# A change to a kernel

A Trainium2 kernel in Tile for eight cores. Each change is traced through the code before it is run; then its result is given, and at the end why.

## The inputs

From the reference program:

~~~python
kernel_name = 'mk_early_fusion_d1_tok_img1024_r4_28f49a'
~~~

The reference program's inputs, by name, type and shape, before any split over the cores:

~~~text
x: bfloat16 [8, 1024, 256, 4]
txt: bfloat16 [8, 32, 256]
L0_tok_conv_w: bfloat16 [1024, 4]
L0_tok_conv_b: bfloat16 [1024]
L0_tok_read: bfloat16 [4]
L0_attn_Wq: bfloat16 [256, 256]
L0_attn_bq: bfloat16 [256]
L0_attn_Wk: bfloat16 [256, 256]
L0_attn_bk: bfloat16 [256]
L0_attn_Wv: bfloat16 [256, 256]
L0_attn_bv: bfloat16 [256]
L0_attn_Wo: bfloat16 [256, 256]
L0_attn_bo: bfloat16 [256]
L0_attn_m: bfloat16 [16]
L0_ffn_Wg: bfloat16 [8, 256]
L0_ffn_W1: bfloat16 [8, 256, 1024]
L0_ffn_b1: bfloat16 [8, 1024]
L0_ffn_W2: bfloat16 [8, 1024, 256]
L0_ffn_b2: bfloat16 [8, 256]
~~~

## The kernel

This version passes the check below.

~~~python
import numpy as np
import ml_dtypes
import concourse.bass as bass
import concourse.tile as tile
from concourse import mybir
from concourse.libnrt import (
    TRN2_NUM_CORES_PER_NODE,
    PhysicalAddress,
    get_dma_mask_from_physical,
    logical_to_physical_core_id,
)
from concourse.kernels.custom_comms.operand import DstId, remote_transfer
BF = mybir.dt.bfloat16
F32 = mybir.dt.float32
F16 = mybir.dt.float16
U16 = mybir.dt.uint16
U32 = mybir.dt.uint32
I32 = mybir.dt.int32
A = mybir.AluOpType
AF = mybir.ActivationFunctionType
AX = mybir.AxisListType
ET = mybir.EngineType
CAP = 320
CAPS = 336
YN = 1104 + CAPS
CAPG = 2218.0
NE = 8
GROUPS = [list(range(0, 4)), list(range(4, 9))]
NODE = TRN2_NUM_CORES_PER_NODE
def input_shard_spec():
    b = ("core_a", "core_b", "hbm")
    return {"x": (b, None, None, None), "txt": (b, None, None)}
def rank0_sends(node_id_4):
    phys = [logical_to_physical_core_id(lg, node_id_4, trn_type="TRN2") for lg in range(NODE)]
    progs = {}
    for lg, ps in enumerate(phys):
        dst = phys[lg - lg % 8]
        progs[ps] = (lg % 8, dst, get_dma_mask_from_physical(ps, dst))
    return tuple(progs[p] for p in range(NODE))
def kernel(tc, ins, outs):
    nc = tc.nc
    V, S_, G, T = nc.vector, nc.scalar, nc.gpsimd, nc.tensor
    out = outs[0]
    ins = {k: v[tuple(slice(None) for _ in v.shape)] for k, v in ins.items()}
    p = np.arange(128)
    cbh = {}
    parts = []
    def add(name, a):
        cbh[name] = (sum(q.shape[1] for q in parts), a.shape[1])
        parts.append(np.asarray(a, np.float32))
    add("ident", np.eye(128))
    add("mask32", (p[:, None] // 4 == np.arange(32)[None]))
    add("m4", (p[:, None] % 4 == np.arange(4)[None]))
    na0 = sum(q.shape[1] for q in parts)
    add("blk16", (p[:, None] // 16 == p[None] // 16))
    add("tri", (p[:, None] < p[None]))
    add("ones", np.ones((128, 128)))
    add("ecaps", np.tile(CAPS * np.arange(8.0), (128, 1)))
    cb_np = np.concatenate(parts, 1).astype(ml_dtypes.bfloat16)
    cbl = dict(cbh)
    cbh.clear()
    parts.clear()
    add("iota16", np.tile(np.arange(16.0), (128, 1)))
    add("iota8", np.tile(np.arange(8.0), (128, 1)))
    add("rsel", (p[:, None] % 16 == p[None] % 16))
    add("m8", (p[:, None] // 16 == np.arange(8)[None]))
    add("tokid", (p[:, None] + 128.0 * np.arange(5)[None]) * ((p[:, None] < 32) | (np.arange(5)[None] < 4)))
    add("lt8", np.tile((np.arange(8)[None] < np.arange(8)[:, None]).reshape(1, 64), (128, 1)))
    add("ones1", np.ones((128, 128)))
    cf_np = np.concatenate(parts, 1).astype(np.float32)
    cfl = dict(cbh)
    ch_np = np.tile(16.0 * np.arange(NE * CAPS // 16), (128, 1)).astype(np.float16)
    ch_d = nc.inline_tensor(ch_np, name="ch")
    cb_d = nc.inline_tensor(cb_np, name="cb")
    cf_d = nc.inline_tensor(cf_np, name="cf")
    same = rank0_sends(0) == rank0_sends(1)
    inc_all = sum(bin(m).count("1") for r, d, m in rank0_sends(0)[:8] if r != 0)
    from contextlib import ExitStack
    with ExitStack() as st:
        cst = st.enter_context(tc.sbuf_pool(name="cst", bufs=1))
        wk = st.enter_context(tc.sbuf_pool(name="wk", bufs=2))
        pa = tc.sbuf_pool(name="pa", bufs=1)
        pa_ = pa.__enter__()
        xd = ins["x"].rearrange("b t d v -> (b t) (d v)").rearrange("(i p) c -> p i c", p=128)
        xall = pa_.tile([128, 8, 1024], BF, name="xall")
        zw = cst.tile([128, 512], BF, name="zw")
        V.memset(zw[:], 0.0)
        cb = cst.tile([128, cb_np.shape[1]], BF, name="cb")
        cvs = pa_.tile([8, 640], BF, name="cvs")
        iota16a = cst.tile([128, NE * CAPS // 16], F16, name="iota16a")
        rd = pa_.tile([128, 4], BF, name="rd")
        cf = cst.tile([128, cf_np.shape[1]], F32, name="cf")
        wqkv = pa_.tile([128, 2, 768], BF, name="wqkv")
        wo = cst.tile([128, 2, 256], BF, name="wo")
        brow = cst.tile([1, 1024], BF, name="brow")
        onesr = cst.tile([1, 512], BF, name="onesr")
        mrow = cst.tile([128, 16], BF, name="mrow")
        stg = pa_.tile([98, 128], BF, name="stg")
        txt = pa_.tile([32, 256], BF, name="txt")
        w1 = cst.tile([128, NE, 2, 1024], BF, name="w1")
        w2 = cst.tile([128, NE, 8, 256], BF, name="w2")
        S_.dma_start(cvs[:, 0:512], ins["L0_tok_conv_w"].rearrange("(k p) j -> k (p j)", k=8))
        S_.dma_start(cb[:, 0:na0], cb_d[:, 0:na0])
        G.dma_start(rd[:], ins["L0_tok_read"].partition_broadcast(128))
        for i in (0, 1):
            nc.sync.dma_start(xall[:, i, :], xd[:, i, :])
        S_.dma_start(cvs[:, 512:640], ins["L0_tok_conv_b"].rearrange("(k p) -> k p", k=8))
        G.dma_start(txt[:], ins["txt"].rearrange("b t d -> (b t) d"))
        G.dma_start(mrow[:], ins["L0_attn_m"].partition_broadcast(128))
        G.dma_start(cb[:, na0:], cb_d[:, na0:])
        G.dma_start(cf[:], cf_d[:])
        G.dma_start(iota16a[:], ch_d[:])
        nc.sync.dma_start(xall[:, 2:4, :], xd[:, 2:4, :])
        for j, n in enumerate(("L0_attn_Wk", "L0_attn_Wv", "L0_attn_Wq")):
            nc.sync.dma_start(wqkv[:, :, j * 256 : (j + 1) * 256], ins[n].rearrange("(c p) f -> p c f", p=128))
        for i in (4, 6):
            nc.sync.dma_start(xall[:, i : i + 2, :], xd[:, i : i + 2, :])
        for j, n in enumerate(("L0_attn_bk", "L0_attn_bv", "L0_attn_bo", "L0_attn_bq")):
            nc.sync.dma_start(brow[:, j * 256 : (j + 1) * 256], ins[n].unsqueeze(0))
        nc.sync.dma_start(wo[:], ins["L0_attn_Wo"].rearrange("(c p) f -> p c f", p=128))
        nc.sync.dma_start(stg[0:64, :], ins["L0_ffn_b1"].rearrange("e (m p) -> (e m) p", p=128))
        nc.sync.dma_start(stg[64:80, :], ins["L0_ffn_b2"].rearrange("e (m p) -> (e m) p", p=128))
        nc.sync.dma_start(stg[80:82, :], ins["L0_attn_bq"].rearrange("(m p) -> m p", p=128))
        nc.sync.dma_start(stg[82:98, :], ins["L0_ffn_Wg"].rearrange("e (m p) -> (e m) p", p=128))
        for e in range(NE):
            nc.sync.dma_start(w1[:, e], ins["L0_ffn_W1"][e].rearrange("(c p) h -> p c h", p=128))
            nc.sync.dma_start(w2[:, e], ins["L0_ffn_W2"][e].rearrange("(m p) d -> p m d", p=128))
        V.memset(onesr[:], 1.0)
        def cbs(n):
            o, w = cbl[n]
            return cb[:, o : o + w]
        def cfs(n):
            o, w = cfl[n]
            return cf[:, o : o + w]
        ident = cbs("ident")
        ones = cbs("ones")
        h = cst.tile([128, 9, 256], F32, name="h")
        h2 = h
        hnT = pa_.tile([128, 2, 1056], BF, name="hnT")
        qhT = cst.tile([128, 2, 1056], BF, name="qhT")
        recv = cst.tile([128, 7, 9, 256], BF, name="recv")
        xT = pa_.tile([128, 8, 1028], BF, name="xT")
        V.memset(xT[:, :, 0:4], 0.0)
        psA = tc.psum_pool(name="psA", bufs=1)
        pp = psA.__enter__()
        st.enter_context(tc.manual_schedule())
        kvb = pp.tile([128, 512], F32, name="kvb")
        kvacc = kvb[:, 0:256].rearrange("p (a b) -> p a b", a=2)
        def warm(n, N=512):
            for _ in range(n):
                T.matmul(kvb[:, 0:N], lhsT=zw[:, 0:128], rhs=zw[:, 0:N], start=True, stop=True)
        warm(10)
        cvp = pp.tile([128, 5, 8], BF, tag="misc", name="misc", bufs=1)
        for j in range(5):
            src = cvs[:, 0:512].rearrange("k (p j) -> k p j", j=4)[:, :, j] if j < 4 else cvs[:, 512:640]
            T.transpose(cvp[:, j, :], src, ident[0:8, 0:8])
        rp = cst.tile([128, 4], F32, name="rp")
        V.tensor_tensor(rp[:], rd[:], cbs("m4"), op=A.mult)
        readp = cst.tile([128, 1], F32, name="readp")
        V.tensor_reduce(readp[:], rp[:], axis=AX.X, op=A.add)
        cwr = pa_.tile([128, 8, 4], F32, name="cwr")
        V.tensor_scalar(cwr[:], cvp[:, 0:4, :].rearrange("p j k -> p k j"), readp[:], None, op0=A.mult)
        Sm = pa_.tile([128, 32, 32], BF, name="Sm")
        for q, eng in ((0, V), (1, G)):
            eng.tensor_tensor(
                Sm[:, q * 16 : q * 16 + 16, :],
                cbs("mask32").unsqueeze(1).to_broadcast([128, 16, 32]),
                cwr[:, q * 4 : q * 4 + 4, :].rearrange("p k j -> p (k j)").unsqueeze(2).to_broadcast([128, 16, 32]),
                op=A.mult,
            )
        warm(12)
        cbT = cst.tile([128, 8], BF, name="cbT")
        V.tensor_copy(cbT[:], cvp[:, 4, :])
        mrd = pa_.tile([128, 32], BF, name="mrd")
        V.tensor_scalar(mrd[:], cbs("mask32"), readp[:], None, op0=A.mult)
        hbp = pp.tile([128, 256], F32, tag="hp", name="hp", bufs=2)
        for k in range(8):
            T.matmul(hbp[:, k * 32 : k * 32 + 32], lhsT=cbT[:, k : k + 1].to_broadcast([128, 128]), rhs=mrd[:], start=True, stop=True)
        hb = pa_.tile([128, 256], F32, name="hb")
        V.tensor_copy(hb[:], hbp[:])
        cvals = cst.tile([128, 6], F32, name="cvals")
        for j, v in enumerate((float(np.e), 1056.0, -0.5, 1e-5, 1e-30)):
            V.memset(cvals[:, j : j + 1], v)
        ec, c1056, cmh, ceps, ctiny = (cvals[:, j : j + 1] for j in range(5))
        mm = cst.tile([128, 2, 8], F32, name="mm")
        V.tensor_tensor(mm[:], mrow[:].rearrange("p (a b) -> p a b", a=2), cfs("m8").unsqueeze(1).to_broadcast([128, 2, 8]), op=A.mult)
        sc = cst.tile([128, 2], F32, name="sc")
        V.tensor_reduce(sc[:], mm[:], axis=AX.X, op=A.add)
        V.tensor_scalar(sc[:], sc[:], -1.0, 80.0, op0=A.mult, op1=A.min)
        G.tensor_tensor(sc[:], ec.to_broadcast([128, 2]), sc[:], op=A.pow)
        V.tensor_scalar(sc[:], sc[:], 1.0, None, op0=A.add)
        V.reciprocal(sc[:], sc[:])
        V.tensor_scalar(sc[:], sc[:], -1.0, None, op0=A.mult)
        G.tensor_tensor(sc[:], c1056.to_broadcast([128, 2]), sc[:], op=A.pow)
        rep16 = cst.tile([16, 128], F16, name="rep16")
        V.tensor_copy(rep16[:], cfs("rsel")[0:16, :])
        def layernorm(src, dst, P, act, eng):
            bs = wk.tile([128, 6], F32, name="bs", bufs=4)
            V.bn_stats(bs[0:P, :], src)
            mv = wk.tile([128, 2], F32, name="mv", bufs=4)
            V.bn_aggr(mv[0:P, :], bs[0:P, :])
            rs = wk.tile([128, 1], F32, name="rs", bufs=4)
            if act:
                S_.activation(rs[0:P, :], mv[0:P, 1:2], AF.Abs_reciprocal_sqrt, bias=ceps[0:P])
            else:
                V.tensor_scalar(rs[0:P, :], mv[0:P, 1:2], 1e-5, None, op0=A.add)
                G.tensor_tensor(rs[0:P, :], rs[0:P, :], cmh[0:P], op=A.pow)
            if eng is S_:
                nm = wk.tile([128, 1], F32, name="nm", bufs=4)
                V.scalar_tensor_tensor(nm[0:P, :], mv[0:P, 0:1], -1.0, rs[0:P, :], op0=A.mult, op1=A.mult)
                S_.activation(dst, src, AF.Identity, bias=nm[0:P, :], scale=rs[0:P, :])
            else:
                eng.tensor_scalar(dst, src, mv[0:P, 0:1], rs[0:P, :], op0=A.subtract, op1=A.mult)
        G.memset(recv[:].rearrange("p a b c -> p (a b c)").bitcast(U32), 0)
        dact = cst.tile([128, 1], F32, name="dact")
        T.matmul(kvb[:, 0:256], lhsT=zw[0:1, 0:128], rhs=zw[0:1, 0:256], start=True, stop=False, skip_group_check=True)
        G.tensor_copy(h[0:32, 8, :], txt[:])
        def late_prep():
            stp = pp.tile([128, 98], BF, tag="misc", name="misc", bufs=1)
            T.transpose(stp[:], stg[:], ident[0:98, 0:98])
            bT = cst.tile([128, 82], F32, name="bT")
            V.tensor_copy(bT[:], stp[:, 0:82])
            wgT = cst.tile([128, 8, 2], BF, name="wgT")
            V.tensor_copy(wgT[:].rearrange("p e c -> p (e c)"), stp[:, 82:98])
            return bT, wgT
        def tile_a(i):
            P = 128 if i < 8 else 32
            t0 = i * 128
            if i < 8:
                tp = pp.tile([128, 8, 128], BF, tag="tp", name="tp", bufs=2)
                for k in range(8):
                    T.transpose(tp[:, k, :], xall[:, i, k * 128 : k * 128 + 128], ident)
                S_.activation(xT[:, 0:4, 3 + t0 : 131 + t0], tp[:, 0:4, :], AF.Copy)
                V.tensor_copy(xT[:, 4:8, 3 + t0 : 131 + t0], tp[:, 4:8, :])
                yield
                hp = pp.tile([128, 256], F32, tag="hp", name="hp", bufs=2)
                for k in range(8):
                    for j in range(4):
                        T.matmul(hp[:, k * 32 : k * 32 + 32], lhsT=xT[:, k, t0 + j : t0 + j + 128], rhs=Sm[:, k * 4 + j, :], start=j == 0, stop=j == 3)
                V.tensor_tensor(h[:, i, :], hp[:], hb[:], op=A.add)
            else:
                G.tensor_copy(h[0:32, 8, :], txt[:])
            hn = wk.tile([128, 256], BF, name="hn")
            layernorm(h[0:P, i, :], hn[0:P, :], P, True, G if i < 6 else V)
            yield
            tp = pp.tile([128, 2, 128], BF, tag="misc", name="misc", bufs=1)
            for c in range(2):
                T.transpose(tp[:, c, 0:P], hn[0:P, c * 128 : c * 128 + 128], ident[0:P, 0:P])
            S_.activation(hnT[:, :, t0 : t0 + P], tp[:, :, 0:P], AF.Copy)
            yield
            kv = pp.tile([128, 512], F32, tag="kv", name="kv", bufs=2)
            T.matmul(kv[0:P, :], lhsT=ones[0:1, 0:P], rhs=brow[:, 0:512], start=True, stop=False)
            for c in range(2):
                T.matmul(kv[0:P, :], lhsT=hnT[:, c, t0 : t0 + P], rhs=wqkv[:, c, 0:512], start=False, stop=c == 1)
            sq = pa_.tile([128, 256], BF, name="sq", bufs=2)
            S_.activation(sq[0:P, :], kv[0:P, 0:256], AF.Square)
            ssq = wk.tile([128, 16], F32, name="ssq")
            V.tensor_reduce(ssq[0:P, :], sq[0:P, :].rearrange("p (a b) -> p a b", b=16), axis=AX.X, op=A.add)
            inv = wk.tile([128, 16], F32, name="inv")
            V.tensor_scalar(ssq[0:P, :], ssq[0:P, :], 1e-24, None, op0=A.max)
            S_.activation(inv[0:P, :], ssq[0:P, :], AF.Abs_reciprocal_sqrt)
            vv = pa_.tile([128, 256], BF, name="vv", bufs=2)
            S_.activation(vv[0:P, :], kv[0:P, 256:512], AF.Copy)
            yield
            kh = pa_.tile([128, 256], BF, name="kh", bufs=2)
            V.tensor_tensor(
                kh[0:P, :].rearrange("p (a b) -> p a b", b=16),
                kv[0:P, 0:256].rearrange("p (a b) -> p a b", b=16),
                inv[0:P, :].unsqueeze(2).to_broadcast([P, 16, 16]),
                op=A.mult,
            )
            yield
            for c in range(2):
                T.matmul(kvacc[:, c, :], lhsT=vv[0:P, c * 128 : c * 128 + 128], rhs=kh[0:P, c * 128 : c * 128 + 128],
                         start=False, stop=i == 7 and c == 1, skip_group_check=True)
        def q_block(t0, N):
            for f in range(2):
                qp = pp.tile([128, 512], F32, tag="tp", name="qp", bufs=2)
                T.matmul(qp[:, 0:N], lhsT=brow[:, 768 + f * 128 : 896 + f * 128], rhs=onesr[:, 0:N], start=True, stop=False)
                for c in range(2):
                    T.matmul(qp[:, 0:N], lhsT=wqkv[:, c, 512 + f * 128 : 640 + f * 128], rhs=hnT[:, c, t0 : t0 + N], start=False, stop=c == 1)
                sq = pa_.tile([128, 512], BF, name="sqq", bufs=2)
                S_.activation(sq[:, 0:N], qp[:, 0:N], AF.Square)
                yield
                sp = pp.tile([128, 512], F32, tag="hp", name="sp", bufs=2)
                T.matmul(sp[:, 0:N], lhsT=cbs("blk16"), rhs=sq[:, 0:N], start=True, stop=True)
                iv = pa_.tile([128, 512], F32, name="iv", bufs=2)
                S_.activation(iv[:, 0:N], sp[:, 0:N], AF.Abs_reciprocal_sqrt, bias=ctiny)
                V.scalar_tensor_tensor(qhT[:, f, t0 : t0 + N], iv[:, 0:N], 1e12, qp[:, 0:N], op0=A.min, op1=A.mult)
                yield
        def prep_gen():
            yield
            yield
            yield
            prep["bT"], prep["wgT"] = late_prep()
        prep = {}
        chains = [(0, tile_a(8), 0)] if False else []
        starts = [(i, tile_a(i)) for i in range(8)]
        starts.append((2, tile_a(8)))
        starts.append((9, q_block(0, 512)))
        starts.append((11, q_block(512, 512)))
        starts.append((12, q_block(1024, 32)))
        starts.append((5, prep_gen()))
        starts.sort(key=lambda t: t[0])
        live, tick = [], 0
        while starts or live:
            while starts and starts[0][0] <= tick:
                live.append(starts.pop(0)[1])
            for gen in list(live):
                try:
                    next(gen)
                except StopIteration:
                    live.remove(gen)
            tick += 1
        bT, wgT = prep["bT"], prep["wgT"]
        b1T, b2T = bT[:, 0:64], bT[:, 64:80]
        kvm = pa_.tile([128, 2, 128], BF, name="kvm")
        for c in range(2):
            V.scalar_tensor_tensor(kvm[:, c, :], kvacc[:, c, :], sc[:, c : c + 1], cbs("blk16"), op0=A.mult, op1=A.mult)
        M = cst.tile([128, 2, 256], BF, name="M")
        for c in range(2):
            mp = pp.tile([128, 256], F32, tag="hp", name="hp", bufs=2)
            T.matmul(mp[:], lhsT=kvm[:, c, :], rhs=wo[:, c, :], start=True, stop=True)
            V.tensor_copy(M[:, c, :], mp[:])
        psA.__exit__(None, None, None)
        pa.__exit__(None, None, None)
        pd = st.enter_context(tc.sbuf_pool(name="pd", bufs=1, reuse_waits="tile"))
        ps = st.enter_context(tc.psum_pool(name="psB", bufs=1, reuse_waits="tile"))
        cnt_all = cst.tile([1, 8, 16], F32, name="cnt_all")
        cc = st.enter_context(tc.collective(replica_groups=[list(range(8))], shared_outs=[recv[:], cnt_all[:]], sems=3))
        ys = []
        yps = []
        for k in range(2):
            y = pd.tile([128, YN], U32, name=f"y{k}")
            G.memset(y[:], 0)
            ys.append(y)
            yp = ps.tile([128, 512], F32, name=f"yp{k}")
            T.matmul(yp[:], lhsT=zw[0:1, 0:128], rhs=zw[0:1, 0:512], start=True, stop=True)
            yps.append(yp)
        def misc(shape, dt):
            return ps.tile(shape, dt, tag="misc", name="misc", bufs=2)
        def group(g):
            tiles = GROUPS[g]
            nt = len(tiles)
            ntok = sum(128 if i < 8 else 32 for i in tiles)
            d = dict(g=g, tiles=tiles, nt=nt, ntok=ntok, nb=2 * nt)
            hn2T = pd.tile([128, 576], U32, tag="hn2T", name="hn2T", bufs=2)
            mk = lambda n, shape, dt: d.__setitem__(n, pd.tile(shape, dt, name=f"{n}{g}"))
            d["hn2T"] = hn2T
            mk("lg", [128, nt, 8], F32)
            mk("mx", [128, nt, 8], F32)
            mk("ix", [128, nt, 8], U32)
            mk("oh", [128, 2, nt + 1, 8], BF)
            mk("idx", [128, NE * CAPS // 16 + 2], U16)
            mk("cidx", [128, 2 * nt * 8 + 8], U16)
            G.memset(d["oh"][:, :, nt, :], 0.0)
            G.memset(d["idx"][:, NE * CAPS // 16 :], 0)
            G.memset(d["cidx"][:, 2 * nt * 8 :], 0)
            if 8 in tiles:
                G.memset(d["lg"][:, nt - 1, :], 0.0)
                G.memset(d["mx"][:, nt - 1, :], 0.0)
                G.memset(d["ix"][:, nt - 1, :], 1000)
            return d
        def tile_b(d, ti):
            i = d["tiles"][ti]
            hb16 = d["hn2T"][:].bitcast(BF).rearrange("p (t c) -> p t c", c=2)
            lg, mx, ix = d["lg"], d["mx"], d["ix"]
            P = 128 if i < 8 else 32
            t0 = i * 128
            ap = misc([128, 256], F32)
            T.matmul(ap[0:P, :], lhsT=ones[0:1, 0:P], rhs=brow[:, 512:768], start=True, stop=False)
            for c in range(2):
                T.matmul(ap[0:P, :], lhsT=qhT[:, c, t0 : t0 + P], rhs=M[:, c, :], start=False, stop=c == 1)
            V.tensor_tensor(h2[0:P, i, :], ap[0:P, :], h[0:P, i, :], op=A.add)
            hn = wk.tile([128, 256], BF, name="hn")
            layernorm(h2[0:P, i, :], hn[0:P, :], P, True, S_ if ti % 2 else V)
            yield
            tp = misc([128, 2, 128], BF)
            for c in range(2):
                T.transpose(tp[:, c, 0:P], hn[0:P, c * 128 : c * 128 + 128], ident[0:P, 0:P])
            S_.activation(hb16[:, ti * 128 : ti * 128 + P, :], tp[:, :, 0:P].rearrange("p c t -> p t c"), AF.Copy)
            yield
            lp = misc([128, 8], F32)
            for c in range(2):
                T.matmul(lp[0:P, :], lhsT=hb16[:, ti * 128 : ti * 128 + P, c], rhs=wgT[:, :, c], start=c == 0, stop=c == 1)
            V.tensor_copy(lg[0:P, ti, :], lp[0:P, :])
            V.max(mx[0:P, ti, :], lg[0:P, ti, :])
            V.max_index(ix[0:P, ti, :], mx[0:P, ti, :], lg[0:P, ti, :])
        def phase_c(d):
            g, nt, nb = d["g"], d["nt"], d["nb"]
            n2 = nb + 2
            lg, mx, oh = d["lg"], d["mx"], d["oh"]
            pt = lambda shape, dt, n: pd.tile(shape, dt, name=f"{n}{g}")
            bc4 = lambda ap, k: ap.unsqueeze(1).unsqueeze(1).to_broadcast([128, 2, nt, k])
            ei = pt([128, 2, nt], F32, "ei")
            V.tensor_copy(ei[:], d["ix"][:, :, 0:2].rearrange("p i c -> p c i"))
            V.tensor_tensor(oh[:, :, 0:nt, :], bc4(cfs("iota8"), 8), ei[:].unsqueeze(3).to_broadcast([128, 2, nt, 8]), op=A.is_equal)
            yield
            ohf = oh[:].rearrange("p c i e -> p (c i) e")
            pq = misc([128, n2, 8], F32)
            T.matmul(pq[:].rearrange("p b e -> p (b e)"), lhsT=cbs("tri"), rhs=ohf.rearrange("p b e -> p (b e)"), start=True, stop=False, skip_group_check=True)
            real = [b for b in range(n2) if b % (nt + 1) != nt]
            for b in real:
                T.matmul(pq[:, b + 1 :, :], lhsT=ones, rhs=ohf[:, b, :].unsqueeze(1).to_broadcast([128, n2 - 1 - b, 8]), start=False, stop=False, skip_group_check=True)
            for c in range(2):
                T.matmul(pq[:, c * (nt + 1) : c * (nt + 1) + nt, :], lhsT=ones[0:1, :], rhs=cbs("ecaps")[0:1, :].unsqueeze(1).to_broadcast([1, nt, 8]),
                         start=False, stop=c == 1, skip_group_check=True)
            ecap = pt([128, 2, nt], F32, "ecap")
            V.tensor_scalar(ecap[:], ei[:], float(CAPS), float(CAP), op0=A.mult, op1=A.add)
            yield
            sel = pt([128, n2, 8], F32, "sel")
            V.tensor_tensor(sel[:], pq[:], ohf, op=A.mult)
            psel = pt([128, 2, nt + 1], F32, "psel")
            V.tensor_reduce(psel[:].rearrange("p c i -> p (c i)"), sel[:], axis=AX.X, op=A.add)
            sraw = psel[:, :, 0:nt]
            sli = pt([128, 2, nt], I32, "sli")
            V.tensor_tensor(sli[:], sraw, ecap[:], op=A.min)
            lo = pt([128, 2, nt], I32, "lo")
            V.tensor_scalar(lo[:], sli[:], 15, None, op0=A.bitwise_and)
            hi = pt([128, 2, nt], F32, "hi")
            V.tensor_tensor(hi[:], sli[:], lo[:], op=A.subtract)
            ohb = pt([128, 2, nt, 16], F16, "ohb")
            V.tensor_tensor(ohb[:], bc4(cfs("iota16"), 16), lo[:].unsqueeze(3).to_broadcast([128, 2, nt, 16]), op=A.is_equal)
            V.tensor_tensor(ohb[:], ohb[:], cfs("tokid")[:, 0:nt].unsqueeze(1).unsqueeze(3).to_broadcast([128, 2, nt, 16]), op=A.mult)
            na = NE * CAPS // 16
            ohas = []
            for b in range(nb):
                oha = pd.tile([128, na], F16, tag="oha", name="oha", bufs=10)
                (G if b % 4 == 3 else V).tensor_scalar(oha[:], iota16a[:], hi[:, b // nt, b % nt : b % nt + 1], None, op0=A.is_equal)
                ohas.append(oha)
            pos = pt([128, n2, 8], F32, "pos")
            V.tensor_copy(pos[:], pq[:])
            ne = pt([128, 8], I32, "ne")
            V.tensor_scalar(ne[:], pos[:, n2 - 1, :], 1.0, float(CAP), op0=A.max, op1=A.min)
            yield
            ip = misc([16, na], F32)
            for b in range(nb):
                T.matmul(ip[:], lhsT=ohb[:, b // nt, b % nt, :], rhs=ohas[b][:], start=b == 0, stop=b == nb - 1)
            i16 = pt([16, na], F16, "i16")
            S_.activation(i16[:], ip[:], AF.Copy)
            yield
            ip2 = misc([128, na], F32)
            T.matmul(ip2[:], lhsT=rep16[:], rhs=i16[:], start=True, stop=True)
            idx = d["idx"]
            V.tensor_scalar(idx[:, 0:na], ip2[:], float(d["ntok"] - 1), None, op0=A.min)
            xs = pd.tile([128, NE * CAPS], U32, tag="xs", name="xs", bufs=2)
            for k in range(4):
                a0 = k * 2 * CAPS // 16
                G.indirect_copy(xs[:, k * 2 * CAPS : (k + 1) * 2 * CAPS], d["hn2T"][:, 0 : d["ntok"]], idx[:, a0 : a0 + 2 * CAPS // 16 + 1], True)
            d.update(xs=xs, pos=pos, ne=ne)
            yield
            olt = pt([128, 2, nt, 8], BF, "olt")
            V.tensor_tensor(olt[:], ei[:].unsqueeze(3).to_broadcast([128, 2, nt, 8]), bc4(cfs("iota8"), 8), op=A.is_lt)
            yield
            of = misc([128, 8], F32)
            for b in range(nb):
                T.matmul(of[:], lhsT=ones, rhs=olt[:, b // nt, b % nt, :], start=b == 0, stop=b == nb - 1)
            off = pt([128, 8], I32, "off")
            V.tensor_copy(off[:], of[:])
            d["off"] = off
            offd = pt([128, 8], F32, "offd")
            V.tensor_tensor(offd[:], of[:], cbs("ecaps"), op=A.subtract)
            yield
            e2 = pt([128, nt, 9], F32, "e2")
            V.tensor_tensor(e2[:, :, 0:8], lg[:], mx[:, :, 0:1].to_broadcast([128, nt, 8]), op=A.subtract)
            V.tensor_tensor(e2[:, :, 8], mx[:, :, 1], mx[:, :, 0], op=A.subtract)
            th = pt([128, nt, 9], F32, "th")
            S_.activation(th[:], e2[:], AF.Tanh, scale=0.5)
            dn = pt([128, nt, 9], F32, "dn")
            V.tensor_scalar(dn[:], th[:], -1.0, 1.0, op0=A.mult, op1=A.add)
            V.reciprocal(dn[:], dn[:])
            V.scalar_tensor_tensor(th[:], th[:], 1.0, dn[:], op0=A.add, op1=A.mult)
            z = pt([128, nt], F32, "z")
            V.tensor_reduce(z[:], th[:, :, 0:8], axis=AX.X, op=A.add)
            gt = pt([128, 2, nt], F32, "gt")
            V.reciprocal(gt[:, 0, :], z[:])
            V.tensor_tensor(gt[:, 1, :], gt[:, 0, :], th[:, :, 8], op=A.mult)
            yield
            p2 = pt([128, 2, nt], F32, "p2")
            V.scalar_tensor_tensor(p2[:], ei[:], -float(CAPS), sraw, op0=A.mult, op1=A.add)
            ov = pt([128, 2, nt], F32, "ov")
            V.tensor_scalar(ov[:], p2[:], float(CAP), 1e6, op0=A.is_ge, op1=A.mult)
            osel = pt([128, 2, nt, 8], F32, "osel")
            V.tensor_tensor(osel[:], oh[:, :, 0:nt, :], bc4(offd[:], 8), op=A.mult)
            cs = pt([128, 2, nt], F32, "cs")
            V.tensor_reduce(cs[:], osel[:], axis=AX.X, op=A.add)
            V.tensor_tensor(cs[:], cs[:], sraw, op=A.add)
            yield
            rsx = pt([128, nb, 8], F32, "rsx")
            V.tensor_tensor(rsx[:], cfs("m8").unsqueeze(1).to_broadcast([128, nb, 8]),
                            cs[:].rearrange("p c i -> p (c i)").unsqueeze(2).to_broadcast([128, nb, 8]), op=A.mult)
            yield
            cp = misc([128, nb * 8], F32)
            T.matmul(cp[:], lhsT=cfs("rsel"), rhs=rsx[:].rearrange("p b a -> p (b a)"), start=True, stop=True)
            V.tensor_scalar(d["cidx"][:, 0 : nb * 8], cp[:], 1103.0, None, op0=A.min)
            d.update(p2=p2, gt=gt, ov=ov)
        def drops(ds):
            tots = []
            for d in ds:
                nt = d["nt"]
                tots.append((d["pos"][:, nt, :], d["pos"][:, 2 * nt + 1, :]))
            (a0, a), (b0, b) = tots
            cnt = cst.tile([128, 2, 8], F32, name="cnt")
            g1 = cst.tile([128, 8], F32, name="g1c1")
            V.tensor_tensor(g1[:], a, a0, op=A.subtract)
            g2 = cst.tile([128, 8], F32, name="g2c1")
            V.tensor_tensor(g2[:], b, b0, op=A.subtract)
            V.tensor_tensor(cnt[:, 0, :], a0, b0, op=A.add)
            V.tensor_tensor(cnt[:, 1, :], g1[:], g2[:], op=A.add)
            inc = cc.remote_dma_broadcast_einops(cnt_all[:], cnt[0:1].rearrange("p c e -> p (c e)"), remote_sem=cc.sems[0], repeat="R p f -> S p R f")
            cc.wait_inc(cc.sems[0], inc, acquire=[cnt_all[:]])
            for _ in range(14):
                yield
            cps = misc([128, 128], F32)
            T.matmul(cps[:], lhsT=cfs("ones1")[0:1, :], rhs=cnt_all[:].rearrange("p r f -> p (r f)"), start=True, stop=True)
            ca = cst.tile([128, 8, 2, 8], F32, name="ca")
            V.tensor_copy(ca[:].rearrange("p r c e -> p (r c e)"), cps[:])
            yield
            pid = V.partition_id()
            ltm = cst.tile([128, 8], F32, name="ltm")
            V.tensor_copy(ltm[:], cfs("lt8")[:, bass.ds(pid * 8, 8)])
            cm = cst.tile([128, 8, 2, 8], F32, name="cm")
            V.tensor_tensor(cm[:].rearrange("p r c e -> p r (c e)"), ca[:].rearrange("p r c e -> p r (c e)"), ltm[:].unsqueeze(2).to_broadcast([128, 8, 16]), op=A.mult)
            base = cst.tile([128, 2, 8], F32, name="base")
            V.tensor_reduce(base[:].rearrange("p c e -> p (c e)"), cm[:].rearrange("p r c e -> p (c e) r"), axis=AX.X, op=A.add)
            t0 = cst.tile([128, 8], F32, name="tall0")
            V.tensor_reduce(t0[:], ca[:, :, 0, :].rearrange("p r e -> p e r"), axis=AX.X, op=A.add)
            V.tensor_tensor(base[:, 1, :], base[:, 1, :], t0[:], op=A.add)
            yield
            for k, d in enumerate(ds):
                nt = d["nt"]
                adj = cst.tile([128, 2, 8], F32, name=f"adj{k}")
                V.tensor_tensor(adj[:, 1, :], base[:, 1, :], (a0, b0)[k], op=A.subtract)
                if k == 0:
                    V.tensor_copy(adj[:, 0, :], base[:, 0, :])
                else:
                    V.tensor_tensor(adj[:, 0, :], base[:, 0, :], a0, op=A.add)
                    V.tensor_tensor(adj[:, 1, :], adj[:, 1, :], g1[:], op=A.add)
                sl = cst.tile([128, 2, nt, 8], F32, name=f"sl{k}")
                V.tensor_tensor(sl[:], d["oh"][:, :, 0:nt, :], adj[:].unsqueeze(2).to_broadcast([128, 2, nt, 8]), op=A.mult)
                rk = cst.tile([128, 2, nt], F32, name=f"rk{k}")
                V.tensor_reduce(rk[:], sl[:], axis=AX.X, op=A.add)
                V.tensor_tensor(rk[:], rk[:], d["p2"][:], op=A.add)
                V.tensor_tensor(rk[:], rk[:], d["ov"][:], op=A.add)
                V.scalar_tensor_tensor(d["gt"][:], rk[:], CAPG, d["gt"][:], op0=A.is_lt, op1=A.mult)
                yield
        def ffn(d):
            g = d["g"]
            xs = d["xs"][:].bitcast(BF).rearrange("p (s c) -> p s c", c=2)
            yb = ys[g][:].bitcast(BF).rearrange("p (s c) -> p s c", c=2)
            def load_width(e):
                sl = d["ne"][0:1, e : e + 1]
                j = e % 4
                rp_ = T.value_load(sl, min_val=1, max_val=CAP)
                P1, P2 = T.shape_register(2 * j), T.shape_register(2 * j + 1)
                T.move_shape([P1, P2], [[(1, rp_)], [(2, rp_)]])
                ra = S_.value_load(sl, min_val=1, max_val=CAP)
                A1 = S_.shape_register(j)
                S_.move_shape([A1], [[(1, ra)]])
                return P1, P2, A1
            def f2(pv, dc):
                e, hT, (P1, P2, A1) = pv
                yp = yps[dc]
                for m in range(8):
                    T.matmul(yp[:, 0:CAP].shape_from_register(P1), lhsT=w2[:, e, m, dc * 128 : dc * 128 + 128], rhs=hT[:, m, :].shape_from_register(P1), start=m == 0, stop=m == 7)
                if dc == 0:
                    d["ro"] = V.value_load(d["off"][0:1, e : e + 1], min_val=0, max_val=1088)
                V.tensor_scalar(yb[:, bass.ds(d["ro"], CAP), dc], yp[:, 0:CAP], b2T[:, 2 * e + dc : 2 * e + dc + 1], None, op0=A.add)
            prev = None
            for e in range(NE):
                R = load_width(e)
                P1, P2, A1 = R
                hT = pd.tile([128, 8, CAP], BF, tag="hT", name="hT", bufs=2)
                for m in range(8):
                    acc = ps.tile([128, 512], F32, tag="acc", name="acc", bufs=4)
                    for c in range(2):
                        T.matmul(acc[:, 0:CAP].shape_from_register(P1), lhsT=w1[:, e, c, m * 128 : m * 128 + 128], rhs=xs[:, e * CAPS : e * CAPS + CAP, c].shape_from_register(P2), start=c == 0, stop=c == 1)
                    S_.activation(hT[:, m, :].shape_from_register(A1), acc[:, 0:CAP].shape_from_register(A1), AF.Gelu, bias=b1T[:, e * 8 + m : e * 8 + m + 1])
                    if prev is not None and m % 4 == 3:
                        f2(prev, m // 4)
                    yield
                prev = (e, hT, R)
            f2(prev, 0)
            f2(prev, 1)
        def combine(d):
            g, nt, nb = d["g"], d["nt"], d["nb"]
            tiles = d["tiles"]
            yg = pd.tile([128, 1280], U32, name=f"yg{g}")
            L = 528 if nt == 4 else 576
            ny = 1040 if nt == 4 else 1104
            for s in (0, nt * 128):
                G.indirect_copy(yg[:, s : s + L], ys[g][:, 0:ny], d["cidx"][:, s // 16 : s // 16 + L // 16 + 1], True)
            ygb = yg[:].bitcast(BF).rearrange("p (s c) -> p s c", c=2)
            fin = pd.tile([128, nt, 256], BF, name=f"fin{g}")
            if 8 in tiles:
                G.memset(fin[32:64, nt - 1, :], 0.0)
                G.memset(fin[64:128, nt - 1, :], 0.0)
            for _ in range(16 if g == 0 else 0):
                yield
            for ti, i in enumerate(tiles):
                P = 128 if i < 8 else 32
                tp = misc([128, 2, 2, 128], BF)
                for k in range(2):
                    b = k * nt + ti
                    for c in range(2):
                        T.transpose(tp[0:P, k, c, :], ygb[:, b * 128 : b * 128 + P, c], ident)
                tmp = wk.tile([128, 256], F32, name="tmp")
                V.scalar_tensor_tensor(tmp[0:P, :], tp[0:P, 0].rearrange("p c d -> p (c d)"), d["gt"][0:P, 0, ti : ti + 1], h2[0:P, i, :], op0=A.mult, op1=A.add)
                V.scalar_tensor_tensor(fin[0:P, ti, :], tp[0:P, 1].rearrange("p c d -> p (c d)"), d["gt"][0:P, 1, ti : ti + 1], tmp[0:P, :], op0=A.mult, op1=A.add)
                yield
                yield
            t0, t1 = tiles[0], tiles[-1] + 1
            sem = cc.sems[1 + g]
            for arm in tc.SwitchCoreId([ET.Pool], n=NODE if same else 4 * NODE):
                rank, dst, mask = rank0_sends(arm.node_id_4 & 1)[arm.pa.phys]
                if rank == 0:
                    cc.wait_inc(sem, inc_all, acquire=[recv[:, :, t0:t1, :]])
                else:
                    pa2 = PhysicalAddress.from_phys(dst)
                    cc.remote_dma_fused([
                        remote_transfer(dst_ids=[DstId(rid=pa2.rid, pnc=pa2.pnc)], dma_engine_mask=mask, remote_sem=sem.sem,
                                        src=fin[:], dst=recv[:, rank - 1, t0:t1, :])
                    ])
            q = [nc.sync] if g == 0 else [nc.sync, nc.scalar]
            full = [i for i in tiles if i < 8]
            nf = len(full)
            for r in range(8):
                o = out[r, full[0] * 128 : full[0] * 128 + nf * 128, :].rearrange("(i p) d -> p i d", p=128)
                q[r % len(q)].dma_start(o, fin[:, 0:nf, :] if r == 0 else recv[:, r - 1, t0 : t0 + nf, :])
            if 8 in tiles:
                q[0].dma_start(out[0, 1024:1056, :], fin[0:32, nt - 1, :])
                q[-1].dma_start(out[1:8, 1024:1056, :].rearrange("r p d -> p r d"), recv[0:32, :, 8, :])
        def step(gen):
            try:
                next(gen)
                return True
            except StopIteration:
                return False
        ds = [group(0), group(1)]
        jobs = [tile_b(d, ti) for d in ds for ti in range(d["nt"])]
        live, started = [], 0
        c0 = phase_c(ds[0])
        done0, n0 = 0, ds[0]["nt"]
        while started < len(jobs) or live:
            if started < len(jobs):
                live.append((started, jobs[started]))
                started += 1
            if done0 >= n0:
                step(c0)
            for t in list(live):
                if not step(t[1]):
                    live.remove(t)
                    done0 += t[0] < n0
        while step(c0):
            pass
        f = ffn(ds[0])
        side = [phase_c(ds[1]), drops(ds)]
        k = 0
        while step(f):
            k += 1
            if k % 3 == 0 and side and not step(side[0]):
                side.pop(0)
        f = ffn(ds[1])
        side.append(combine(ds[0]))
        k = 0
        while step(f):
            k += 1
            if k % 2 == 0 and side and not step(side[0]):
                side.pop(0)
        while side:
            if not step(side[0]):
                side.pop(0)
        for _ in combine(ds[1]):
            pass
~~~

## The check

Each version is built for the chip and then run in the instruction-level simulator with its race detector on. The run must end, and the outputs must be finite and agree with the reference within bounds. A version can fail by a data race, a semaphore race, a deadlock, NaN or inf, wrong values, a read of memory that it has not written, or a refusal by the build. The simulator fills memory that was never written with NaN and refuses most reads of bytes that still belong to an earlier tile. Tile gives a tile its slot at its first write; tiles of one tag take their slots in the order in which the code first writes them, while other ready work may be reordered; a deadlock over slots is found when the kernel is built.

## Change 1, to the kernel above

~~~diff
--- before.py
+++ after.py
@@ -85,6 +85,9 @@
         xall = pa_.tile([128, 8, 1024], BF, name="xall")
         zw = cst.tile([128, 512], BF, name="zw")
         V.memset(zw[:], 0.0)
+        dact = cst.tile([128, 1], F32, name="dact")
+        V.memset(dact[:], 1.0)
+        S_.activation(dact[:], dact[:], AF.Abs_reciprocal_sqrt)
         cb = cst.tile([128, cb_np.shape[1]], BF, name="cb")
         cvs = pa_.tile([8, 640], BF, name="cvs")
         iota16a = cst.tile([128, NE * CAPS // 16], F16, name="iota16a")
@@ -211,8 +214,6 @@
                 S_.activation(dst, src, AF.Identity, bias=nm[0:P, :], scale=rs[0:P, :])
             else:
                 eng.tensor_scalar(dst, src, mv[0:P, 0:1], rs[0:P, :], op0=A.subtract, op1=A.mult)
-        G.memset(recv[:].rearrange("p a b c -> p (a b c)").bitcast(U32), 0)
-        dact = cst.tile([128, 1], F32, name="dact")
         T.matmul(kvb[:, 0:256], lhsT=zw[0:1, 0:128], rhs=zw[0:1, 0:256], start=True, stop=False, skip_group_check=True)
         G.tensor_copy(h[0:32, 8, :], txt[:])
         def late_prep():
@@ -230,8 +231,10 @@
                 tp = pp.tile([128, 8, 128], BF, tag="tp", name="tp", bufs=2)
                 for k in range(8):
                     T.transpose(tp[:, k, :], xall[:, i, k * 128 : k * 128 + 128], ident)
-                S_.activation(xT[:, 0:4, 3 + t0 : 131 + t0], tp[:, 0:4, :], AF.Copy)
-                V.tensor_copy(xT[:, 4:8, 3 + t0 : 131 + t0], tp[:, 4:8, :])
+                if i % 2:
+                    V.tensor_copy(xT[:, :, 3 + t0 : 131 + t0], tp[:])
+                else:
+                    S_.activation(xT[:, :, 3 + t0 : 131 + t0], tp[:], AF.Copy)
                 yield
                 hp = pp.tile([128, 256], F32, tag="hp", name="hp", bufs=2)
                 for k in range(8):
@@ -259,7 +262,7 @@
             inv = wk.tile([128, 16], F32, name="inv")
             V.tensor_scalar(ssq[0:P, :], ssq[0:P, :], 1e-24, None, op0=A.max)
             S_.activation(inv[0:P, :], ssq[0:P, :], AF.Abs_reciprocal_sqrt)
-            vv = pa_.tile([128, 256], BF, name="vv", bufs=2)
+            vv = pa_.tile([128, 256], BF, name="vv", bufs=4)
             S_.activation(vv[0:P, :], kv[0:P, 256:512], AF.Copy)
             yield
             kh = pa_.tile([128, 256], BF, name="kh", bufs=2)
@@ -288,6 +291,10 @@
                 S_.activation(iv[:, 0:N], sp[:, 0:N], AF.Abs_reciprocal_sqrt, bias=ctiny)
                 V.scalar_tensor_tensor(qhT[:, f, t0 : t0 + N], iv[:, 0:N], 1e12, qp[:, 0:N], op0=A.min, op1=A.mult)
                 yield
+        def q_all():
+            yield from q_block(0, 512)
+            yield from q_block(1024, 32)
+            yield from q_block(512, 512)
         def prep_gen():
             yield
             yield
@@ -296,17 +303,15 @@
         prep = {}
         chains = [(0, tile_a(8), 0)] if False else []
         starts = [(i, tile_a(i)) for i in range(8)]
-        starts.append((2, tile_a(8)))
-        starts.append((9, q_block(0, 512)))
-        starts.append((11, q_block(512, 512)))
-        starts.append((12, q_block(1024, 32)))
+        starts.append((0, tile_a(8)))
+        starts.append((8, q_all()))
         starts.append((5, prep_gen()))
         starts.sort(key=lambda t: t[0])
         live, tick = [], 0
         while starts or live:
             while starts and starts[0][0] <= tick:
                 live.append(starts.pop(0)[1])
-            for gen in list(live):
+            for gen in list(live)[::-1]:
                 try:
                     next(gen)
                 except StopIteration:
@@ -314,6 +319,7 @@
             tick += 1
         bT, wgT = prep["bT"], prep["wgT"]
         b1T, b2T = bT[:, 0:64], bT[:, 64:80]
+        G.memset(recv[:].rearrange("p a b c -> p (a b c)").bitcast(U32), 0)
         kvm = pa_.tile([128, 2, 128], BF, name="kvm")
         for c in range(2):
             V.scalar_tensor_tensor(kvm[:, c, :], kvacc[:, c, :], sc[:, c : c + 1], cbs("blk16"), op0=A.mult, op1=A.mult)
@@ -645,12 +651,12 @@
             if started < len(jobs):
                 live.append((started, jobs[started]))
                 started += 1
-            if done0 >= n0:
-                step(c0)
-            for t in list(live):
+            for t in list(live)[::-1]:
                 if not step(t[1]):
                     live.remove(t)
                     done0 += t[0] < n0
+            if done0 >= n0:
+                step(c0)
         while step(c0):
             pass
         f = ffn(ds[0])
~~~

### Trace

1. The hunks in order.
 - `dact` (cst, [128,1] F32) moves up, gains a VectorE memset to 1.0 and an in-place ScalarE `Abs_reciprocal_sqrt`.
 - The early GpSimd memset of `recv` and the old `dact` line go.
 - The `xT` evacuation goes to one engine per tile: VectorE for odd i, ScalarE for even.
 - `vv` goes from 2 to 4 buffers.
 - `q_all` chains the three `q_block` calls.
 - Start ticks become 0 for `tile_a(8)` and 8 for `q_all`; each tick walks `live` newest first.
 - `G.memset(recv...)` lands after the loop, before `kvm`.
 - The `tile_b` loop is also newest first, and `step(c0)` follows the jobs.

2. `dact`. Who writes it before the read? `V.memset(dact[:], 1.0)` covers all 128x1 elements, and the activation reads and writes those same bytes, giving 1. The dependency is an ordinary tile one. The old unwritten `dact` is gone, so there is one definition, and no later reader. Operand kinds are legal: SBUF to SBUF, no bias, the same form as the `inv` call. Growth is one small cst slot plus 2 x 512 bytes for `vv`. cst is about 120 KiB, pa about 56 KiB, wk a few KiB, together below about 208 KiB.

3. The `xT` copy. Output `xT[:, :, 3+t0:131+t0]` is [128,8,128], and `tp[:]` is [128,8,128] bf16, 2048 bytes, exactly one bank. Coverage of the eight k planes is unchanged. Column offset 3 is element-aligned for bf16, and the Trainium skill's rule in "SBUF" needs no more than that. One engine now reads the bank rather than two.

4. Newest first: does tile n's stage 0 overwrite what tile n-1's stage 1 still needs? Stage 0 of tile n writes columns 128n+3 to 128n+130. Stage 1 of n-1 reads columns 128(n-1)+j for 128 columns, j up to 3, hence up to 128n+2. For n=1: writes 131..258, reads 0..130. Disjoint. Tile n's own left halo, columns 128n..128n+2, was written by tile n-1 one tick earlier. The last write ends at 1026 of 1028; columns 0..2 stay zero from the memset.

5. First ticks by hand; sorting is stable, so `live` is [t0, t8, t1, ...].
 - Tick 0: t8 does layernorm, then t0 stage 0.
 - Tick 1: t1 s0, t8 misc transpose, t0 s1.
 - Tick 2: t2 s0, t1 s1, t8 kv, t0 s2.
 - Tick 3: t3 s0, t2 s1, t1 s2, t8 kh, t0 s3 (kv).
 - Tick 4: t4 s0, t3 s1, t2 s2, t1 s3 (kv), t8 kvacc, t0 s4 (kh).
 - Tick 5: prep, t5 s0, t4 s1, t3 s2, t2 s3, t1 s4, t0 s5.

6. Can a slot be needed before a release that is written later?
 - `kv` (2): at tick 4 t1 needs a third tile; t8's last read, its kh, was at tick 3. At tick 5 t2 needs t0's slot; t0's kh ran at tick 4. At most two are live.
 - `hn` (2): t_n s1 writes, then t_{n-1} s2 reads; two live. t8's hn is read in tick 1 before t0 writes its own.
 - `inv` (2): written in s3, read in s4; two live.
 - `kh` (2): written in s4, read in s5; two live. At tick 4 t8 reads its own before t0 writes.
 - `vv`: written s3, read s5. At tick 5 t2's, t1's and t0's are live together, because t2 s3 precedes t0 s5. Two buffers would cycle; four hold it. This is the place where the reversal would have deadlocked, and the `bufs=4` line closes it.
 - `sq`, `ssq`, `bs`, `mv`, `rs`, hp and misc tiles start and end inside one stage. `stp` too, at tick 8.

7. `q_all` and tag `tp`. t7's stage 0 is at tick 7; `q_all` begins at tick 8, so no transposed tile competes. `qp` spans one yield, and the chained blocks keep only one live. `sp` in tag hp ends inside its step while t7 s1 uses the other turn at tick 8. Data: block (0,512) reads hnT of t0..t3, written by tick 5. Block (1024,32) runs at ticks 12 to 15; t8 wrote those columns at tick 1. Block (512,512) starts at tick 16; t7's s2 was at tick 9. All writes precede the reads in program order.

8. kvacc accumulation. The zero matmul on `kvb[:, 0:256]` with `start=True` still precedes every tile. t8 adds at tick 4, t0 at tick 5, t7 last at tick 12, so `stop` for i==7, c==1 is still the last matmul. No other `start=True` touches that bank after the zeroing one; the warm calls come before it.

9. `recv` memset moved. Does any reader or remote writer come before it? The only later uses are `shared_outs=[recv[:], ...]`, the remote transfers, the `cc.wait_inc` with `acquire=[recv[...]]` and the output DMAs. The memset still precedes `tc.collective(...)` in the text, so the peers' ready signal follows a tracked write of recv. Non-zero ranks still read initialised zeros. GpSimd writing SBUF is legal. No data race follows.

10. `tile_b` reversed. `ap`, `tp`, `lp` each live inside one step in misc (2). `hn`: job n writes, job n-1 then reads; two live.
 Job 3 finishes at tick 5, and `c0` now takes its first step at the end of tick 5, after all four tiles wrote `ix`, `lg`, `mx`. `pq` is written at the end of tick 6 and read at the end of tick 7 by `sel` and `pos`. Between come job 7 `ap`, job 6 `tp`, job 5 `lp`: does holding one misc slot across three tiles block? Each is read out before the next one starts, so the free second slot serves all three; slots come from a pool of free ones. Previously the same three sat between the same steps as `lp`, `tp`, `ap`. `ip`, `ip2`, `of` and `cp` are consumed in the step that writes them.

11. Weighing. The riskiest new access is the newest-first `vv` write, three live at once, closed by `bufs=4`; next is the xT halo, closed by disjoint columns. No unordered access, misplaced accumulation or uninitialised read was found. The forecast is that this version passes.

Verdict before the run: it passes the check (chance of passing: 92 in 100).

### Result

The version passed the check.

## Why change 1 passed

A near version deadlocked:

~~~text
concourse.bass_interp.DeadlockException: Deadlock detected!
Tile kv_519 (needed by I-520, InstMatmult from kernel.py::255) is waiting for a slot of tag 'kv' (without tag= or offset=, a tile's tag is its name) of pool 'psA' (bufs=2); all of that tag's slots are held by kv_437, kv_502.
If the tiles on a line above must be live at the same time, raise bufs= for their tag or give some of them another tag.
Core 0, ins I-521, InstMatmult from kernel.py::257 deadlocked waiting for instruction I-520, InstMatmult from kernel.py::255 to start in instruction I-521
[cut]
~~~

From that version to this one:

~~~diff
--- before.py
+++ after.py
@@ -263,5 +263,5 @@
             V.tensor_scalar(ssq[0:P, :], ssq[0:P, :], 1e-24, None, op0=A.max)
             S_.activation(inv[0:P, :], ssq[0:P, :], AF.Abs_reciprocal_sqrt)
-            vv = pa_.tile([128, 256], BF, name="vv", bufs=2)
+            vv = pa_.tile([128, 256], BF, name="vv", bufs=4)
             S_.activation(vv[0:P, :], kv[0:P, 256:512], AF.Copy)
             yield
@@ -292,4 +292,8 @@
                 V.scalar_tensor_tensor(qhT[:, f, t0 : t0 + N], iv[:, 0:N], 1e12, qp[:, 0:N], op0=A.min, op1=A.mult)
                 yield
+        def q_all():
+            yield from q_block(0, 512)
+            yield from q_block(1024, 32)
+            yield from q_block(512, 512)
         def prep_gen():
             yield
@@ -300,8 +304,6 @@
         chains = [(0, tile_a(8), 0)] if False else []
         starts = [(i, tile_a(i)) for i in range(8)]
-        starts.append((2, tile_a(8)))
-        starts.append((9, q_block(0, 512)))
-        starts.append((11, q_block(512, 512)))
-        starts.append((12, q_block(1024, 32)))
+        starts.append((0, tile_a(8)))
+        starts.append((8, q_all()))
         starts.append((5, prep_gen()))
         starts.sort(key=lambda t: t[0])
~~~

It holds because at every request for a `kv` tile at most one earlier one still waits for its `kh` read, so two slots are enough. The place most easily broken is the newest-first walk, which runs a younger tile's `kv` matmul before an older tile's `kh` read.

In the near version, `starts.append((2, tile_a(8)))` puts t8's `kv` at tick 4, alongside t1's. t0's `kv` was written at tick 3. The reversed order at tick 4 is t8 `kv`, t1 `kv`, then t0 `kh`, so t1 asks for a third slot. The message says both are "held by kv_437, kv_502"; by the order above these are t0's and t8's, the only `kv` tiles written before t1's. t1's `tensor_reduce` into `ssq` depends on that blocked `kv` and precedes t0's `kh` on VectorE in the written order, which `tc.manual_schedule()` keeps. `kh` therefore cannot release t0's slot.

With `starts.append((0, tile_a(8)))`, t8's `kv` comes at tick 2 and its `kh` at tick 3, before t1's `kv` at tick 4.

`q_all` likely prevents a second cycle, not run. With starts at 9, 11 and 12, tick 12 asks for a third `qp` (bufs=2) before the last reads of the two older ones, and their `sp` matmuls stand behind it on TensorE.

The rule comes from the message and the code: work that depends on a tile still waiting for a slot must not precede, on an engine whose order `tc.manual_schedule()` fixes, the read that frees that slot.

On a chip. No chip run of this version is shown, and a pass in the simulator leaves that open.

The trace in hindsight. Step 6 decided it: its `kv` line, "At most two are live", is the real protection, resting on t8's order in step 5. The trace's chosen main risk was `vv` instead, which the printed message does not name.
Step 6, "Two buffers would cycle", is not established. t2's `vv` write would wait on ScalarE for t0's kvacc matmuls, whose inputs were ready by tick 4, and no TensorE work queued ahead of them at tick 5 needs that write. Likely only a stall, not run. Step 11 repeats this ranking.
Step 2, "Growth is one small cst slot": `dact` was already declared in cst, so the change adds no tile to that pool.
Step 7 puts `sp` beside t7 at "tick 8": the first `sp` is at tick 9.
The pass settles the `kv`, `qp` and misc slot doubts, since a deadlock over slots is found when the kernel is built.

To carry over. When a software-pipelined loop is reordered to run newer work first, recount each tag's live tiles at every tick, including irregular entries that skip a stage, and check whether the freeing read sits behind the new request on an engine whose order `tc.manual_schedule()` fixes.
